# A change to a kernel

A Trainium2 kernel in raw Bass. Each change is traced through the code before it is run; then its result is given, and at the end why.

## The inputs

From the reference program:

~~~python
kernel_name = 'mk_prb_d2_jaxref_r8_40acb0'
~~~

The reference program's inputs, by name, type and shape:

~~~text
L0_attn_x: float32 [4, 512, 128]
L0_attn_W_disp: float32 [128, 256]
L0_attn_W_val: float32 [128, 128]
L0_attn_rel_pos_emb: float32 [64, 16]
L0_attn_W_strain: float32 [16, 16]
L0_attn_W_pos: float32 [16, 16]
L0_attn_W_bond: float32 [16, 1]
L0_attn_W_dmg: float32 [16, 16]
L0_attn_b_dmg: float32 [16]
L0_attn_W_dmg_out: float32 [16, 1]
L0_attn_b_dmg_out: float32 [1]
L0_attn_W_cproj: float32 [128, 128]
L0_ffn_scale: float32 [128]
L0_ffn_gate_w: float32 [16, 128]
L0_ffn_gate_b: float32 [16]
L0_ffn_mlp1_w: float32 [16, 256, 128]
L0_ffn_mlp1_b: float32 [16, 256]
L0_ffn_mlp2_w: float32 [16, 128, 128]
L0_ffn_mlp2_b: float32 [16, 128]
L1_attn_w_qkv: float32 [128, 384]
L1_attn_w_out: float32 [128, 128]
L1_ffn_rw1: float32 [128, 512]
L1_ffn_rb1: float32 [512]
L1_ffn_rw2: float32 [512, 8]
L1_ffn_rb2: float32 [8]
L1_ffn_W1: float32 [8, 128, 512]
L1_ffn_b1: float32 [8, 512]
L1_ffn_W2: float32 [8, 512, 128]
L1_ffn_b2: float32 [8, 128]
~~~

## The kernel

This version passes the check below. Parts that the changes do not touch are left out, as marked.

~~~python
from contextlib import ExitStack
import concourse.bass as bass
from concourse import mybir
F32 = mybir.dt.float32
F32R = mybir.dt.float32r
I32 = mybir.dt.int32
U32 = mybir.dt.uint32
BF16 = mybir.dt.bfloat16
ALU = mybir.AluOpType
ACT = mybir.ActivationFunctionType
AX = mybir.AxisListType
P = 128
B, T, C = 4, 512, 128
NT = T // P
TT = B * NT
H0, BD, HS = 16, 16, 8
WIN = 64
G = 2
HG = H0 // G
PAD = WIN - 1
TP = PAD + T + 1
JQ = WIN // 4
NG = 8
ORDER = (1, 0, 2, 3)
E0, K0, I0 = 16, 4, 128
LIMIT, ALPHA = 7.0, 1.702
H1, HD = 16, 8
HQ = 4
# ... lines 29 to 33 left out
ROWS = 4 * GROUPS * P
# ... lines 35 to 38 left out
RING = 4
WIDE = 3
BLK = 32
SPAN = BLK + WIN - 1
# ... lines 43 to 55 stand in the diff
SCALE1 = float(C) ** -0.5
# ... lines 57 to 63 left out
def chain_of(engine, count):
    def link(instruction):
        engine.wait_ge(count.sem, count.inc(instruction))
# ... lines 67 to 81 stand in the diff
    ctx = ExitStack()
    with ctx:
        def sb(name, shape, dt=F32, where=ctx):
            return where.enter_context(nc.sbuf_tensor(name, shape, dt))
# ... lines 86 to 89 left out
        ident = sb("ident", [P, P])
# ... lines 91 to 101 left out
        with ExitStack() as l0:
            first_layer(nc, t_in, l0, sb, psum, sem, ident, ACC, nhalf, stats, mv, rstd, carried)
# ... lines 104 to 136 left out
def first_layer(nc, t_in, l0, sb, psum, sem, ident, ACC, nhalf, stats, mv, rstd, carried):
    x = t_in["L0_attn_x"].rearrange("b t c -> (b t) c").rearrange("(n p) c -> p n c", p=P)
    attT, wcp, route, b2r, d_zero, _ = carried
    xnT = sb("xnT", [P, B, TP], F32, l0)
    rows = sb("rows", [P, TT, XROW], F32, l0)
# ... lines 142 to 151 left out
    goali = sb("goali", [P, NTILE0], U32, l0)
# ... lines 153 to 158 left out
    index = sb("index", [E0, 32], F32, l0)
# ... lines 160 to 162 left out
    wad = sb("wad", [P, G, 2, P], F32, l0)
    PT = sb("PT", [P, WIN], F32, l0)
    lred = sb("lred", [P, 2, 4, 32], F32, l0)
    mz = sb("mz", [P, JQ, WIN], F32, l0)
    bdmg = sb("bdmg", [P, 1], F32, l0)
    bdo = sb("bdo", [P, 1], F32, l0)
    wval = sb("wval", [P, C], F32, l0)
    lones = sb("lones", [P, 4, 32], F32, l0)
# ... lines 171 to 176 stand in the diff
    d_attn_w, d_gate_w, d_mlp_w = sem("d_attn_w"), sem("d_gate_w"), sem("d_mlp_w")
    xs = nc.dram_tensor("xs", [ROWS, C], F32, kind="Internal").ap()
    carried[-1].append(xs)
    band = nc.dram_tensor("band", [NT, P, 32 * P], F32, kind="Internal").ap()
    xs0 = nc.dram_tensor("xs0", [ROWS0, XROW], F32, kind="Internal").ap()
# ... lines 182 to 198 stand in the diff
        wcol = sb("wcol", [P, 2], F32, su)
        wblk = sb("wblk", [P, 2, HG, BD], F32, su)
        rel = sb("rel", [WIN, BD], F32, su)
        relT = sb("relT", [BD, WIN], F32, su)
# ... lines 203 to 209 left out
        bpart = sb("bpart", [P, 4, P], BF16, su)
# ... lines 211 to 217 stand in the diff
        eq = sb("eq", [P, TT, E0], F32, su)
# ... lines 219 to 224 stand in the diff
        xn_ready, tf_ready = sem("xn_ready"), sem("tf_ready")
# ... lines 226 to 229 left out
        def _(sp):
            for b in range(B):
                sp.dma_start(X[:, NT * b:NT * b + NT, :], x[:, NT * b:NT * b + NT, :]).then_inc(d_x[b], 16)
            with nc.allow_non_contiguous_dma(reason="small weights"):
                sp.dma_start(w1r[:], dram_rows(t_in["L0_ffn_mlp1_w"], 0, [[2 * C, I0], [2 * I0 * C, E0], [1, C]])).then_inc(d_mlp_w, 16)
                sp.dma_start(w2r[:], t_in["L0_ffn_mlp2_w"].rearrange("e h i -> h e i")).then_inc(d_mlp_w, 16)
                sp.dma_start(wval[:], t_in["L0_attn_W_val"]).then_inc(d_small, 16)
                for half in range(2):
                    sp.dma_start(wcp[64 * half:64 * half + 64, :, :],
                                 t_in["L0_attn_W_cproj"].rearrange("(g r) n -> r g n", g=G)).then_inc(d_small, 16)
                sp.dma_start(b2r[:], t_in["L0_ffn_mlp2_b"]).then_inc(d_small, 16)
            sp.wait_ge(small_pool, 3)
            zeros = Z[:, ZQ:JQ, :].rearrange("p q t -> p (q t)")
            flat = xs0.rearrange("(p n) c -> p (n c)", p=P)
# ... lines 244 to 249 stand in the diff
            sp.wait_ge(mlp_sb, 8)
            sp.dma_start(w2d.rearrange("e p c -> p e c"), w2T[:]).then_inc(d_small, 16)
        @block.gpsimd
        def _(pool):
            link = chain_of(pool, s_pool)
            link(pool.memset(ident[:], 0.0))
            pool.affine_select(out=ident[:], in_=ident[:], compare_op=ALU.not_equal, fill=1.0, base=0,
                               pattern=[[-1, P]], channel_multiplier=1).then_inc(small_pool, 1)
            link(pool.memset(nhalf[:], -0.5))
            link(pool.memset(ones8[:], 1.0))
            link(pool.affine_select(out=mask8[:], in_=ones8[:], compare_op=ALU.is_ge, fill=0.0, base=0,
# ... lines 261 to 266 stand in the diff
                                    base=-PAD, pattern=[[1, WIN]], channel_multiplier=1))
# ... lines 268 to 280 left out
            pool.tensor_copy(mt2[:], mt[:].rearrange("t (q j) -> t q j", j=4).unsqueeze(2).to_broadcast([WIN, JQ, 32, 4])
                             ).then_inc(small_pool, 1)
# ... lines 283 to 422 left out
        def _(pe):
            def rows(b):
# ... lines 425 to 487 left out
            pe.wait_ge(small_pool, 4)
# ... lines 489 to 496 left out
    items_reduced, banks_free = sem("items_reduced"), sem("banks_free")
    strain_ready, gelu_done, th_ready = sem("strain_ready"), sem("gelu_done"), sem("th_ready")
    tok_turned, tok_moved, h_ready, xg_ready, sig_ready, s_ready, y_ready, y_used = (
        sem(n) for n in ("moe_turned", "moe_moved", "h_ready", "xg_ready", "sig_ready", "s_ready", "y_ready", "y_used"))
    d_scatter, d_w2, goals_ready = sem("d_scatter0"), sem("d_w2_"), sem("goals_ready")
    d_xl, d_ys, d_w1 = ([sem(f"{what}_{n}_") for n in range(2)] for what in ("d_xl", "d_ys", "d_w1"))
    d_yg = (d_parts, d_w2)
# ... lines 504 to 507 left out
    d_in = [[sem(f"d_band_in{k}_{half}") for half in range(2)] for k in range(NT)]
    band_pe, band_act, band_dve, vw_pe, vw_sb, nd_pe, rc_ready, att_ready = (
        sem(n) for n in ("band_pe", "band_act", "band_dve", "vw_pe", "vw_sb", "nd_pe", "rc_ready", "att_ready"))
    wide_zero, side_pe, side_sb = sem("wide_zero"), sem("side_pe"), sem("side_sb")
# ... lines 512 to 518 stand in the diff
            a = ACC[:, t, :]
            ins = v.scalar_tensor_tensor(out=a, in0=yg[k % 2][:, t, :], scalar=gates0[:, k, t:t + 1], in1=a, op0=ALU.mult, op1=ALU.add)
        ins.then_inc(added, 1)
    def gate_values(pool):
        link = chain_of(pool, s_pool)
        for k in range(K0):
            link(pool.tensor_tensor(gt, key, top[:, :, k:k + 1].to_broadcast([P, TT, E0]), ALU.subtract))
            link(pool.tensor_scalar(gt, gt, 0.0, 1.0, ALU.is_equal, ALU.mult))
            link(pool.tensor_tensor(gt, gt, route[:], ALU.mult))
            for w in (8, 4, 2):
                link(pool.tensor_tensor(gt[:, :, 0:w], gt[:, :, 0:w], gt[:, :, w:2 * w], ALU.add))
# ... lines 530 to 543 stand in the diff
                since = attT[0:E0, 0, 1, 2 * I0:2 * I0 + 2 * NTILE0].rearrange("p (n t) -> p n t", n=2)
                own = attT[0:E0, 0, 1, 2 * I0 + 2 * NTILE0:2 * I0 + 3 * NTILE0]
            rest = ring[:, RING - 1, 0]
            halves = ring[:, RING - 1, 1].bitcast(BF16)
            third = rest.rearrange("p b t -> p (b t)").bitcast(BF16)[:, 0:B * T].rearrange("p (b t) -> p b t", b=B)
            parts = (halves[:, :, 0:T], halves[:, :, T:2 * T], third)
            LG = psum(f"LG{g}", [P, 2, 2, T], lp)
            SD = psum(f"SD{g}", [P, 2, T], lp)
            PH = psum(f"PH{g}", [P, T], lp)
            PY = psum(f"PY{g}", [P, 4, C], lp)
            block = lp.enter_context(nc.Block())
# ... lines 555 to 561 stand in the diff
                    if n >= 2:
                        sp.wait_ge(tok_turned, n - 1)
                        sp.wait_ge(goals_ready, n - 1)
                    sp.dma_start(xl[:, n % 2], xs0[4 * P * n:4 * P * n + 4 * P, :].rearrange("(n p) c -> p n c", p=P)).then_inc(d_xl[n % 2], 16)
                def weights1(n):
                    if n >= 2:
                        sp.wait_ge(h_ready, n - 1)
                    for a in range(4):
                        e = sp.value_load(owneri[0:1, 4 * n + a:4 * n + a + 1], min_val=0, max_val=E0 - 1)
                        sp.dma_start(w1s[:, n % 2, a, :], w1d[bass.ds(e, 1), :, :].rearrange("o p i -> p (o i)")).then_inc(d_w1[n % 2], 16)
                def weights2(n):
                    if n:
                        sp.wait_ge(y_ready, n)
# ... lines 575 to 586 stand in the diff
                                     zeros.rearrange("p q t -> p (q t)").rearrange("p (g r) -> p g r", g=NG)).then_inc(d_zero, 16)
                    flat = xs.rearrange("(p n) c -> p (n c)", p=P)
                    span = GROUPS * 4 * C // 4
                    for i in range(4):
# ... lines 591 to 619 stand in the diff
                def goals(n):
                    pool.wait_ge(d_xl[n % 2], 16 * (n // 2 + 1))
                    slots, pairs = xl[:, n % 2, :, C:C + K0], xl[:, n % 2, :, C + K0:XROW]
# ... lines 623 to 625 left out
                    link(pool.tensor_tensor(match[:, :, 0:2], match[:, :, 0:2], match[:, :, 2:4], ALU.add))
# ... lines 627 to 649 stand in the diff
                                                    bounds_check=ROWS0 - 1, oob_is_err=True).then_inc(d_scatter, 16)
                goals(groups[0])
                for n in groups:
# ... lines 653 to 668 stand in the diff
                    if it > 7:
                        return
# ... lines 671 to 677 stand in the diff
                    v.wait_ge(th_ready, Q0 + q + 1)
                    t0 = first_step(4 * q)
                    zq = Z[:, q, t0:T]
# ... lines 681 to 723 left out
                def move_out(n):
                    if n is not None:
                        v.wait_ge(y_ready, n + 1)
                        if n >= 2:
                            v.wait_ge(d_ys[n % 2], 64 * (n // 2))
# ... lines 729 to 735 stand in the diff
                    item(5, it)
                    move_out(before)
# ... lines 738 to 747 left out
                    move_out(A)
# ... lines 749 to 770 stand in the diff
                glu_out(moe_groups(g, 7)[1])
                move_out(moe_groups(g, 7)[1])
                logits(1, 15)
            @block.scalar
            def _(act):
                def gelu(n, it):
# ... lines 777 to 779 left out
                        return
# ... lines 781 to 787 stand in the diff
                    f = 2 * pe_item(g, it, n)
                    tiles = ring[:, slot, 0, :, t0:T]
                    act.wait_ge(sd_ready, f + 1)
                    act.activation(ring[:, slot, 1, 0:2, t0:T], SD[:, :, t0:T], ACT.Gelu).then_inc(sd_taken, 1)
                    act.activation(tiles, tiles, ACT.Gelu)
                    act.wait_ge(sd_ready, f + 2)
                    act.activation(ring[:, slot, 1, 2:4, t0:T], SD[:, :, t0:T], ACT.Gelu).then_inc(gelu_done, 1)
# ... lines 795 to 801 stand in the diff
                                   bias=bdo[:, 0:1], scale=0.5).then_inc(th_ready, 1)
                def sig(n):
                    if n is not None:
                        act.wait_ge(xg_ready, n + 1)
                        act.activation(t2[:], xg[:], ACT.Tanh, scale=ALPHA / 2).then_inc(sig_ready, 1)
                def body(it):
# ... lines 808 to 816 left out
                    gelu(8, it)
# ... lines 818 to 826 stand in the diff
                    body(it)
            @block.tensor
            def _(pe):
                def reduce(n, it):
# ... lines 831 to 835 left out
                    slot, par, t0 = n % RING, q % 2, first_step(j)
                    if n % 4 == 0:
                        pe.wait_ge(banks_free, Q0 + q + 1)
                    pe.wait_ge(gelu_done, N0 + j + 1)
                    for s in range(2):
                        for b in range(B):
                            mm = pe.matmul(LG[32 * b:32 * b + 32, par, s, t0:T], lred[:, s, n % 4, :], ring[:, slot, s, b, t0:T],
                                           start=(n % 4 == 0), stop=(n % 4 == 3))
                    mm.then_inc(items_reduced, 1)
# ... lines 845 to 863 stand in the diff
                                      start=True, stop=False)
                    for i in range(2):
                        for q in range(4):
                            mm = pe.matmul(SD[32 * q:32 * q + 32, i, t0:T], eyes[0:96, 4, :], DS[0:96, q, 2 * half + i, PAD + t0:PAD + T],
                                           start=False, stop=True)
                    mm.then_inc(sd_ready, 1)
                def count():
# ... lines 871 to 884 left out
                def tables():
                    pe.wait_ge(small_dve, 7)
                    pe.matmul(PYf[:, 2 * P:2 * P + NTILE0], b1r[:, 0:2 * I0:2], own[:], start=True, stop=True)
                    pe.matmul(PYf[0:32, 3 * P:3 * P + NTILE0], index[:], own[:], start=True, stop=True).then_inc(small_pe, 1)
# ... lines 889 to 902 left out
                def expert_out(n):
                    if n is not None:
                        pe.wait_ge(s_ready, n + 1)
                        pe.wait_ge(d_w2, 64 * (n + 1))
                        pe.wait_ge(y_used, n)
                        for a in range(4):
                            mm = pe.matmul(PY[:, a, :], xg[:, P * a:P * a + P], w2s[:, a, :], start=True, stop=True)
                        mm.then_inc(y_ready, 1)
                def body(it):
                    A, B_ = moe_groups(g, it)
# ... lines 913 to 919 stand in the diff
                    strain(5, it, 0)
                    turn(B_)
                    strain(5, it, 1)
# ... lines 923 to 934 left out
                    strain(10, it, 0)
                    strain(10, it, 1)
                if g == 0:
# ... lines 938 to 953 stand in the diff
            rc = Z[:, 0, 0:2 * P].rearrange("p (a t) -> p a t", a=2)
            ZT = psum(f"ZT{g}", [P, JQ, P], sm)
            WB = psum(f"WB{g}", [P, 4, 4, P], sm)
            block = sm.enter_context(nc.Block())
            M0 = NT * g
# ... lines 959 to 962 left out
            def parts_of(k):
                return ((0, HALF), (HALF, NG)) if k == 0 else ((0, NG),)
            def scored(k):
# ... lines 966 to 971 stand in the diff
                if k == 0 and part == 0 or 0 < k < NT - 1:
                    return d_out[k], 16 * (g + 1)
                return d_out[NT - 1], 32 * g + (32 if k else 16)
# ... lines 975 to 979 left out
            def read(engine, k, half, only=None):
                engine.wait_ge(wide_zero, (WIDE + 1) * g + min(k, WIDE - 1) + 1)
                if k >= WIDE:
                    engine.wait_ge(band_pe, 8 * (M0 + k - WIDE + 1))
                for part, (f, l) in enumerate(parts_of(k)):
                    if only not in (None, part):
                        continue
                    engine.wait_ge(*written(k, part))
# ... lines 988 to 1003 stand in the diff
                def write(k):
                    for part, (f, l) in enumerate(parts_of(k)):
# ... lines 1006 to 1011 stand in the diff
# ... lines 1012 to 1015 left out
                if g == G - 1:
                    for k in range(2):
# ... lines 1018 to 1023 stand in the diff
                v.tensor_tensor(zh, zh, mz[:], ALU.add).then_inc(zm_ready, 1)
                def weigh(k):
                    m, par = M0 + k, k % 2
# ... lines 1027 to 1030 left out
                    for f, l in parts_of(k):
                        v.tensor_reduce(mx[:, par, 4 * f:4 * l], zt[:, 4 * f:4 * l], AX.XY, ALU.max).then_inc(mx_ready, 1)
                        v.wait_ge(mx_ready, 5 * g + (k + 1 if k else f // HALF) + 1)
                        v.tensor_tensor(diffs[par][:, 4 * f:4 * l], zt[:, 4 * f:4 * l],
                                        mx[:, par, 4 * f:4 * l].unsqueeze(2).unsqueeze(3).to_broadcast([P, 4 * (l - f), JQ, 4]),
                                        ALU.subtract).then_inc(zs_ready, 1)
                def turn(k):
                    if k == 0:
                        v.wait_ge(ex_ready, 5 * g + 5)
                    for i in range(1, 8, 2):
                        v.wait_ge(band_pe, 8 * (M0 + k) + i + 1)
                        v.tensor_copy(wtT[:, 4 * i:4 * i + 4, :], turned(i)).then_inc(band_dve, 1)
# ... lines 1043 to 1048 left out
                def bias(i):
                    v.wait_ge(side_pe, 2 * i + 2)
                    a = ACC[:, NT * i:NT * i + NT, :]
                    v.tensor_tensor(a, a, WB[:, 2], ALU.add).then_inc(side_sb, 1)
                for k in range(NT):
                    weigh(k)
                if g == G - 1:
                    for k in range(2):
                        add_rows(v, k, 0)
# ... lines 1058 to 1063 stand in the diff
                        bias(k)
# ... lines 1065 to 1069 left out
            def _(act):
                def weigh(k):
                    if k >= 2:
                        for part in range(len(parts_of(k - 2))):
                            act.wait_ge(*written(k - 2, part))
                    for f, l in parts_of(k):
                        act.wait_ge(zs_ready, 5 * g + (k + 1 if k else f // HALF) + 1)
                        act.activation(zs[:, k % 2, f:l].rearrange("p g s n -> p g n s"),
                                       diffs[k % 2].rearrange("p (g n) q j -> p g n (q j)", n=4)[:, f:l], ACT.Exp).then_inc(ex_ready, 1)
# ... lines 1079 to 1085 stand in the diff
                def values(k):
                    m, par = M0 + k, k % 2
# ... lines 1088 to 1094 left out
                def turn(k):
                    if k == 0:
                        act.wait_ge(ex_ready, 5 * g + 5)
                    for i in range(0, 8, 2):
                        act.wait_ge(band_pe, 8 * (M0 + k) + i + 1)
                        act.copy(wtT[:, 4 * i:4 * i + 4, :], turned(i)).then_inc(band_act, 1)
# ... lines 1101 to 1104 left out
                act.wait_ge(wide_zero, (WIDE + 1) * (g + 1))
# ... lines 1106 to 1115 stand in the diff
                    m, ti = M0 + k, ORDER[k]
# ... lines 1117 to 1120 left out
                    for q in range(JQ):
                        mm = pe.transpose(scored(k)[:, q, :], Z[:, q, P * ti:P * ti + P], ident[:])
                    mm.then_inc(zt_ready, 1)
# ... lines 1124 to 1130 stand in the diff
                    for n in range(NT):
                        t = NT * (i // 2) + n
                        if i % 2 == 0:
                            mm = pe.transpose(WB[0:E0, 2, n, :], route[:, t, :], ident[:])
                        else:
                            mm = pe.matmul(WB[:, 2, n, :], rtT[:, n, :], b2r[:], start=True, stop=True)
                    mm.then_inc(side_pe, 1)
# ... lines 1138 to 1145 left out
                def turn(k):
                    m, par = M0 + k, k % WIDE
                    for i in range(8):
                        for part, (f, l) in enumerate(parts_of(k)):
                            if i == f:
                                for half in range(2):
                                    pe.wait_ge(*landed(k, part, half))
                        before = max(4 * m + i // 2 - 1, 0)
# ... lines 1154 to 1160 stand in the diff
                    pe.wait_ge(band_act, 4 * m + 4)
# ... lines 1162 to 1186 left out
                values(0)
# ... lines 1188 to 1201 stand in the diff
    attT, wcp, route, b2r, d_zero, (xs,) = carried
    ys = nc.dram_tensor("ys", [ROWS, C], F32, kind="Internal").ap()
# ... lines 1204 to 1247 left out
    with ExitStack() as su:
# ... lines 1249 to 1275 left out
        def _(pool):
# ... lines 1277 to 1295 left out
            def rows(lo, hi, dst):
# ... lines 1297 to 1372 left out
    KS = sb("KS", [P, 2, HQ, T], F32R, l1)
    QS = sb("QS", [P, 2, HQ, T], F32R, l1)
# ... lines 1375 to 1386 left out
    yo = sb("yo", [P, 2, 4, C], F32, l1)
# ... lines 1388 to 1437 left out
    for s in range(STAGES):
        for n in range(steps[s]):
            both = len(fronts[s]) > 0 and len(backs[s]) > 0
            for k, tasks in ((0, fronts[s]), (1, backs[s])):
                if n < len(tasks):
                    slot = k if both else n % 2
                    if k == 0 and s == 1 and n % 2 and n < START_STEP - 1:
                        slot = 3
# ... lines 1446 to 1463 left out
    def hi_of(b, name):
        slot = slot_of(b, name)
        return hi[slot if slot < 2 else int(name[1])]
    def pairs_of(b, name):
        slot = slot_of(b, name)
        return SS[:, slot, :, :] if slot < 2 else PHh[:].rearrange("p n a t -> p n (a t)")
    def bank_of(b, name):
        slot = slot_of(b, name)
# ... lines 1472 to 1520 left out
    def _(sp):
# ... lines 1522 to 1525 left out
        def store(n):
            sp.wait_ge(y_out, n + 1)
            sp.dma_start(ys[4 * P * n:4 * P * n + 4 * P, :].rearrange("(n p) c -> p n c", p=P), yo[:, n % 2, :, :]).then_inc(d_yo[n % 2], 16)
# ... lines 1529 to 1543 left out
        for kind, n in pieces:
# ... lines 1545 to 1554 left out
        for half in range(2):
# ... lines 1556 to 1560 left out
    def _(pool):
# ... lines 1562 to 1570 left out
        def ranks():
            pool.wait_ge(gate_ready, 1)
            before, tot = counts[:, 0], counts[:, 1]
# ... lines 1574 to 1609 left out
        def slots(k):
# ... lines 1611 to 1615 left out
        def scatter(k):
            for t in range(TT):
                pool.indirect_dma_start(xs[:, :], bass.IndirectOffsetOnAxis(ap=sloti[:, k, t:t + 1], axis=0), XN[:, t, :], None,
                                        bounds_check=ROWS - 1, oob_is_err=True).then_inc(d_scatter, 16)
# ... lines 1620 to 2123 left out
~~~

## The check

Each version is built for the chip and then run in the instruction-level simulator with its race detector on. The run must end, and the outputs must be finite and agree with the reference within bounds. A version can fail by a data race, a semaphore race, a deadlock, NaN or inf, wrong values, a read of memory that it has not written, or a refusal by the build. The simulator fills memory that was never written with NaN and refuses most reads of bytes that still belong to an earlier tile. The race detector takes semaphore waits and drains, with what follows from them, as order. Queue order serves between TensorE's matmuls and transposes, except in the row-tile case below; on another engine it does not order a compute instruction's write after an earlier compute instruction's read, whatever the distance. It also counts as data races, when nothing orders them, two engines on one PSUM bank and 32-partition quadrant, reads included; two matmuls from different row tiles of one tiling mode into one bank and quadrant; and two Pool instructions in which different Q7 cores both read or both write the same 16 partitions, the cores being counted from each operand's start partition. A wait on an engine's compute instruction covers its earlier compute instructions. Most reads of SBUF or PSUM bytes last written under another tensor's name are refused, padding included.

## Change 1, to the kernel above

~~~diff
--- before.py
+++ after.py
@@ -43,13 +43,13 @@
 PE_ITEMS = (1, 2, 4, 5, 7)
 FIRST_PE_ITEMS = (4, 5, 7)
 NPE = len(PE_ITEMS)
-LOOP_PE = 7 * NPE + len(FIRST_PE_ITEMS)
 TILES0 = B * T * K0 // P + E0 - 1
 GROUPS0 = -(-TILES0 // 4)
 NTILE0 = 4 * GROUPS0
 ROWS0 = NTILE0 * P
 ZQ = 12
-MOE_ITS = ((5, 6, 7), (0, 1, 2, 3, 4, 5, 6))
+MOE = ({5: (None, 0), 6: (1, 2), 7: (3, 4)},
+       {**{it: (5 + 2 * it, 6 + 2 * it) for it in range(7)}, 7: (19, None)})
 XROW = C + 2 * K0
 PAIRS0 = B * T * K0
 XZ = -(-NTILE0 * XROW // 2048)
@@ -67,15 +67,13 @@
     return link
 def first_step(j):
     return WIN - 4 - 4 * (j // 4)
-def pe_items(it):
-    return PE_ITEMS if it else FIRST_PE_ITEMS
+def pe_items(g, it):
+    return PE_ITEMS if g or it else FIRST_PE_ITEMS
 def pe_item(g, it, n):
-    return LOOP_PE * g + (NPE * it - NPE + len(FIRST_PE_ITEMS) if it else 0) + pe_items(it).index(n)
+    before = NPE * (8 * g + it) - (NPE - len(FIRST_PE_ITEMS) if g or it else 0)
+    return before + pe_items(g, it).index(n)
 def moe_groups(g, it):
-    if it not in MOE_ITS[g]:
-        return None, None
-    first = 2 * (len(MOE_ITS[0]) * g + MOE_ITS[g].index(it))
-    return first, first + 1
+    return MOE[g].get(it, (None, None))
 def dram_rows(tensor, offset, dims):
     return bass.AP(tensor=tensor.tensor, offset=tensor.offset + offset, ap=dims)
 def build(nc, t_in, out):
@@ -171,6 +169,9 @@
     eyes = sb("eyes", [P, 5, 32], BF16, l0)
     AD = sb("AD", [P, 2, B, TP], F32, l0)
     Z = sb("Z", [P, JQ, T], F32, l0)
+    DSf = sb("DSf", [P, 2 * B * TP], F32, l0)
+    DS = DSf[:].bitcast(BF16).rearrange("p (q b t) -> p q b t", q=4, b=B)
+    yo = rows[:].rearrange("p t x -> p (t x)")[:, 0:8 * C].rearrange("p (a n c) -> p a n c", a=2, n=4)
     d_x = [sem(f"d_x{b}") for b in range(B)]
     ad_pe, ad_sb, d_parts, parts_act, parts_dve = (
         sem(n) for n in ("ad_pe", "ad_sb", "d_parts", "parts_act", "parts_dve"))
@@ -182,17 +183,38 @@
     ys0 = nc.dram_tensor("ys0", [PAIRS0 + ROWS0, C], F32, kind="Internal").ap()
     w1d = nc.dram_tensor("w1d", [E0, P, I0], F32, kind="Internal").ap()
     w2d = nc.dram_tensor("w2d", [E0, P, C], F32, kind="Internal").ap()
+    onesd = nc.dram_tensor("onesd", [3, 4 * B * TP], BF16, kind="Internal").ap()
     d_xs0, d_small = sem("d_xs0"), sem("d_small")
     small_pe, small_act, small_dve, small_pool = sem("small_pe"), sem("small_act"), sem("small_dve"), sem("small_pool")
     s_pool, s_dve = Count(sem("su_pool")), Count(sem("su_dve"))
+    def ones_rows(sp):
+        sp.dma_start(DS[96:99].rearrange("p q b t -> p (q b t)"), onesd[:]).then_inc(d_parts, 16)
+    def clear_edges(pool):
+        pool.memset(DS[0:96, :, :, 0:PAD], 0.0)
+        pool.memset(DS[0:96, :, :, PAD + T:TP], 0.0).then_inc(small_pool, 1)
+    def send_parts(sp, g, parts):
+        sp.wait_ge(small_pool, 5 + g)
+        for n, ready, count in ((0, parts_act, 1), (1, parts_act, 2), (2, parts_dve, 2)):
+            sp.wait_ge(ready, 2 * g + count)
+            for q in range(4):
+                sp.dma_start(DS[32 * n:32 * n + 32, q, :, PAD:PAD + T], parts[n][32 * q:32 * q + 32]).then_inc(d_parts, 16)
+    def strained(v, tile, j, s):
+        t0 = first_step(j)
+        extra = bdmg[:, 0:1] if s else PT[:, j:j + 1]
+        return v.scalar_tensor_tensor(out=tile[:, s, :, t0:T], in0=AD[:, s, :, j + t0:j + T], scalar=extra,
+                                      in1=AD[:, s, :, PAD + t0:PAD + T], op0=ALU.add, op1=ALU.subtract)
+    def store(pool, n):
+        pool.wait_ge(y_used, n + 1)
+        for a in range(4):
+            pool.indirect_dma_start(ys0[:, :], bass.IndirectOffsetOnAxis(ap=goali[:, 4 * n + a:4 * n + a + 1], axis=0), yo[:, n % 2, a, :],
+                                    None, bounds_check=PAIRS0 + ROWS0 - 1, oob_is_err=True).then_inc(d_ys[n % 2], 16)
     with ExitStack() as su:
-        w1T = sb("w1T", [P, E0, I0], F32, su)
-        w2T = sb("w2T", [P, E0, C], F32, su)
         tT = sb("tT", [P, B, T], F32, su)
         X = sb("X", [P, TT, C], F32, su)
         XN = sb("XN", [P, TT, C], F32, su)
         w1r = sb("w1r", [P, E0, C], F32, su)
         w2r = sb("w2r", [P, E0, C], F32, su)
+        mt2 = sb("mt2", [WIN, JQ, 32, 4], F32, su)
         wdisp = sb("wdisp", [P, G, P], F32, su)
         wdispT = sb("wdispT", [P, G, P], F32, su)
         wrep = sb("wrep", [P, 2, BD], F32, su)
@@ -211,7 +233,6 @@
         mask8 = sb("mask8", [P, HG], F32, su)
         ones8 = sb("ones8", [P, HG], F32, su)
         mt = sb("mt", [WIN, WIN], F32, su)
-        mt2 = sb("mt2", [WIN, JQ, 32, 4], F32, su)
         norms = sb("norms", [P, B, 2, NT], F32, su)
         gsc = sb("gsc", [P, TT, E0], F32, su)
         m8 = sb("m8", [P, TT, 8], F32, su)
@@ -219,6 +240,10 @@
         c0 = sb("c0", [P, TT, E0], F32, su)
         c1 = sb("c1", [P, TT, E0], F32, su)
         small = sb("small", [P, 2, TT], F32, su)
+        onesb = sb("onesb", [P, 3 * 4 * B * TP // P], BF16, su)
+        beyond_ring = sb("beyond_ring", [P, 464], F32, su)
+        w1T = sb("w1T", [P, E0, I0], F32, su)
+        w2T = sb("w2T", [P, E0, C], F32, su)
         S = [psum(f"su{i}", [P, 512], su) for i in range(8)]
         block = su.enter_context(nc.Block())
         mv_ready, norm_ready = sem("mv_ready"), sem("norm_ready")
@@ -244,6 +269,9 @@
             for i in range(XZ):
                 w = min(2048, NTILE0 * XROW - 2048 * i)
                 sp.dma_start(flat[:, 2048 * i:2048 * i + w], zeros[:, 0:w]).then_inc(d_xs0, 16)
+            sp.dma_start(onesd.rearrange("r n -> (r n)").rearrange("(p n) -> p n", p=P), onesb[:]).then_inc(d_xs0, 16)
+            sp.wait_ge(d_xs0, 16 * (XZ + 1))
+            ones_rows(sp)
             sp.wait_ge(d_small, 64)
             sp.wait_ge(mlp_sb, 4)
             sp.dma_start(w1d.rearrange("e p i -> p e i"), w1T[:]).then_inc(d_small, 16)
@@ -261,6 +289,7 @@
                                     pattern=[[-BD, HG]], channel_multiplier=1))
             pool.affine_select(out=mask8[:], in_=mask8[:], compare_op=ALU.is_ge, fill=0.0, base=BD - 1,
                                pattern=[[BD, HG]], channel_multiplier=-1).then_inc(small_pool, 1)
+            pool.memset(onesb[:], 1.0)
             pool.memset(Z[:, ZQ:JQ, :], 0.0).then_inc(small_pool, 1)
             pool.wait_ge(small_pool, 3)
             link(pool.affine_select(out=mt[:], in_=Z[0:WIN, ZQ, 0:WIN], compare_op=ALU.is_ge, fill=MASKED,
@@ -512,7 +541,7 @@
     def fetch(sp, k):
         sp.dma_start(yg[k % 2], ys0[B * T * k:B * T * k + B * T, :].rearrange("(n p) c -> p n c", p=P)).then_inc(d_yg[k % 2], 16)
     def add_rows(v, k, half):
-        v.wait_ge(d_yg[k % 2], (192 * G, 64 * GROUPS0)[k % 2] + 16 * (k // 2 + 1))
+        v.wait_ge(d_yg[k % 2], (208 * G, 64 * GROUPS0)[k % 2] + 16 * (k // 2 + 1))
         if k or half:
             v.wait_ge(added, 2 * k + half)
         for t in range(8 * half, 8 * half + 8):
@@ -530,14 +559,12 @@
             link(pool.tensor_tensor(gates0[:, k, :], gt[:, :, 0], gt[:, :, 1], ALU.add))
     for g in range(G):
         with ExitStack() as lp:
+            ring = sb(f"ring{g}", [P, RING, 2, B, T], F32, lp)
             w1s = sb(f"w1s{g}", [P, 2, 4, I0], F32, lp)
             w2s = sb(f"w2s{g}", [P, 4, C], F32, lp)
             xl = sb(f"xl{g}", [P, 2, 4, XROW], F32, lp)
             xsT, t2 = attT[:, G - 1, 0, :], attT[:, G - 1, 1, :]
             xg = sb(f"xg{g}", [P, T], F32, lp)
-            yo = sb(f"yo{g}", [P, 2, 4, C], F32, lp)
-            ring = sb(f"ring{g}", [P, RING, 2, B, T], F32, lp)
-            DS = sb(f"DS{g}", [P, 4, B, TP], BF16, lp)
             if g == 0:
                 tiles_m, tiles_n = attT[0:E0, 0, 0, 2 * P:3 * P], attT[0:E0, 0, 0, 3 * P:3 * P + NTILE0]
                 tiles, held = attT[0:E0, 0, 0, T - 1:T], attT[0:E0, 0, 0, T - 1 - TT:T - 1]
@@ -555,7 +582,7 @@
             N0 = g * WIN
             Q0 = g * JQ
             PYf = PY[:].rearrange("p n c -> p (n c)")
-            groups = [n for it in MOE_ITS[g] for n in moe_groups(g, it)]
+            groups = [n for it in sorted(MOE[g]) for n in MOE[g][it] if n is not None]
             @block.sync
             def _(sp):
                 def tokens(n):
@@ -575,12 +602,13 @@
                     for a in range(4):
                         e = sp.value_load(owneri[0:1, 4 * n + a:4 * n + a + 1], min_val=0, max_val=E0 - 1)
                         sp.dma_start(w2s[:, a, :], w2d[bass.ds(e, 1), :, :].rearrange("o p c -> p (o c)")).then_inc(d_w2, 16)
-                sp.wait_ge(small_pool, 5 + 2 * g)
-                for n, ready, count in ((0, parts_act, 1), (1, parts_act, 2), (2, parts_dve, 2)):
-                    sp.wait_ge(ready, 2 * g + count)
-                    for q in range(4):
-                        sp.dma_start(DS[32 * n:32 * n + 32, q, :, PAD:PAD + T], parts[n][32 * q:32 * q + 32]).then_inc(d_parts, 16)
+                first, end = groups[0], groups[-1] + 1
+                if g:
+                    tokens(first)
+                    tokens(first + 1)
+                    weights1(first)
                 if g == 0:
+                    send_parts(sp, 0, parts)
                     zeros = Z[:, ZQ:JQ, :]
                     for par in range(NT):
                         sp.dma_start(band[par].rearrange("p (g r) -> p g r", g=NG)[:, :, 4 * WIN:],
@@ -591,29 +619,20 @@
                         sp.dma_start(flat[:, span * i:span * i + span], zeros.rearrange("p q t -> p (q t)")[:, 0:span]).then_inc(d_zero, 16)
                     sp.wait_ge(d_small, 96)
                     sp.wait_ge(small_dve, 8)
-                first, end = groups[0], groups[-1] + 1
-                weights1(first)
+                if g == 0:
+                    weights1(first)
                 weights1(first + 1)
                 weights2(first)
                 if g == 0:
                     sp.wait_ge(d_scatter, 16 * TT * K0)
-                tokens(first)
-                tokens(first + 1)
-                for n in range(first, end, 2):
-                    if n > first:
-                        weights2(n)
+                    tokens(first)
+                    tokens(first + 1)
+                for n in groups:
                     if n + 2 < end:
                         weights1(n + 2)
                         tokens(n + 2)
-                        weights1(n + 3)
-                    weights2(n + 1)
-                    if n + 2 < end:
-                        tokens(n + 3)
-                for n in range(2):
-                    sp.wait_ge(d_ys[n], 64 * (end // 2))
-                if g == G - 1:
-                    fetch(sp, 0)
-                    fetch(sp, 1)
+                    if n + 1 < end:
+                        weights2(n + 1)
             @block.gpsimd
             def _(pool):
                 link = chain_of(pool, s_pool)
@@ -627,23 +646,16 @@
                     link(pool.tensor_tensor(goal[:], match[:, :, 0], match[:, :, 1], ALU.add))
                     link(pool.tensor_tensor(goal[:], goal[:], spare[:, 4 * n:4 * n + 4], ALU.add))
                     pool.tensor_copy(goali[:, 4 * n:4 * n + 4], goal[:]).then_inc(goals_ready, 1)
-                def store(n):
-                    pool.wait_ge(y_used, n + 1)
-                    for a in range(4):
-                        pool.indirect_dma_start(ys0[:, :], bass.IndirectOffsetOnAxis(ap=goali[:, 4 * n + a:4 * n + a + 1], axis=0), yo[:, n % 2, a, :],
-                                                None, bounds_check=PAIRS0 + ROWS0 - 1, oob_is_err=True).then_inc(d_ys[n % 2], 16)
                 if g == 0:
                     pool.sem_inc(items_reduced, RING)
                     pool.sem_inc(banks_free, 2)
-                pool.memset(DS[0:96, :, :, 0:PAD], 0.0)
-                pool.memset(DS[0:96, :, :, PAD + T:TP], 0.0).then_inc(small_pool, 1)
-                pool.memset(DS[96:99], 1.0).then_inc(small_pool, 1)
-                pool.wait_ge(small_pool, 6 + 2 * g)
+                    clear_edges(pool)
+                pool.wait_ge(small_pool, 5 + g)
                 for q in range(JQ - 1 if g else ZQ):
                     pool.memset(Z[:, q, 0:first_step(4 * q)], 0.0)
                 if g == 0:
                     pool.wait_ge(small_dve, 6)
-                    pool.wait_ge(d_xs0, 16 * XZ)
+                    pool.wait_ge(d_xs0, 16 * (XZ + 1))
                     for t in range(TT):
                         for k in range(K0):
                             pool.indirect_dma_start(xs0[:, :], bass.IndirectOffsetOnAxis(ap=sloti[:, t, k:k + 1], axis=0), rows[:, t, :], None,
@@ -653,16 +665,13 @@
                     if n < groups[-1]:
                         goals(n + 1)
                     pool.wait_ge(goals_ready, n + 1)
-                    store(n)
+                    if g or n < groups[-1]:
+                        store(pool, n)
             @block.vector
             def _(v):
                 link = chain_of(v, s_dve)
                 def strain(n, j, s):
-                    slot, t0 = n % RING, first_step(j)
-                    extra = bdmg[:, 0:1] if s else PT[:, j:j + 1]
-                    return v.scalar_tensor_tensor(out=ring[:, slot, s, :, t0:T], in0=AD[:, s, :, j + t0:j + T],
-                                                  scalar=extra, in1=AD[:, s, :, PAD + t0:PAD + T],
-                                                  op0=ALU.add, op1=ALU.subtract)
+                    return strained(v, ring[:, n % RING], j, s)
                 def item(n, it):
                     if n >= 8:
                         n, it = n - 8, it + 1
@@ -671,7 +680,7 @@
                     j = 8 * it + n
                     v.wait_ge(items_reduced, N0 + j + 1)
                     ins = strain(n, j, 0)
-                    if n not in pe_items(it):
+                    if n not in pe_items(g, it):
                         ins = strain(n, j, 1)
                     ins.then_inc(strain_ready, 1)
                 def logits(par, q):
@@ -729,7 +738,7 @@
                         v.tensor_copy(yo[:, n % 2], PY[:]).then_inc(y_used, 1)
                 def body(it):
                     A, B_ = moe_groups(g, it)
-                    before = moe_groups(g, it - 1)[1]
+                    before = moe_groups(g, it - 1)[1] if it else None
                     move_in(A)
                     glu_out(before)
                     item(4, it)
@@ -749,22 +758,21 @@
                     logits(0, 2 * it)
                     item(10, it)
                     item(11, it)
-                v.wait_ge(items_reduced, N0 + 1)
-                strain(0, 0, 0)
-                v.wait_ge(parts_act, 2 * g + 1)
-                v.tensor_tensor(rest, AD[:, 1, :, PAD:PAD + T], parts[0], ALU.subtract).then_inc(parts_dve, 1)
                 if g == 0:
+                    v.wait_ge(items_reduced, 1)
+                    strain(0, 0, 0)
+                    v.wait_ge(parts_act, 1)
+                    v.tensor_tensor(rest, AD[:, 1, :, PAD:PAD + T], parts[0], ALU.subtract).then_inc(parts_dve, 1)
                     expert_tiles()
-                strain(0, 0, 1).then_inc(strain_ready, 1)
-                if g == 0:
+                    strain(0, 0, 1).then_inc(strain_ready, 1)
                     token_slots()
-                v.wait_ge(parts_act, 2 * g + 2)
-                v.tensor_tensor(parts[2], rest, parts[1], ALU.subtract).then_inc(parts_dve, 1)
+                    v.wait_ge(parts_act, 2)
+                    v.tensor_tensor(parts[2], rest, parts[1], ALU.subtract).then_inc(parts_dve, 1)
                 item(1, 0)
                 if g == 0:
                     tile_tables()
                 item(2, 0)
-                v.wait_ge(d_parts, 192 * (g + 1))
+                v.wait_ge(d_parts, 208 * (g + 1))
                 item(3, 0)
                 for it in range(8):
                     body(it)
@@ -781,7 +789,7 @@
                     j, slot = 8 * it + n, n % RING
                     t0 = first_step(j)
                     act.wait_ge(strain_ready, N0 + j + 1)
-                    if n not in pe_items(it):
+                    if n not in pe_items(g, it):
                         tiles = ring[:, slot, :, :, t0:T]
                         act.activation(tiles, tiles, ACT.Gelu).then_inc(gelu_done, 1)
                         return
@@ -795,7 +803,7 @@
                 def tanh(par, q):
                     act.wait_ge(items_reduced, RING + N0 + 4 * q + 4)
                     if (g, q) == (0, ZQ):
-                        act.wait_ge(d_xs0, 16 * XZ)
+                        act.wait_ge(d_xs0, 16 * (XZ + 1))
                         act.wait_ge(d_zero, 128)
                     t0 = first_step(4 * q)
                     act.activation(Z[:, q, t0:T], LG[:, par, 1, t0:T], ACT.Tanh,
@@ -818,9 +826,10 @@
                     gelu(9, it)
                     sig(B_)
                     tanh(1, 2 * it + 1)
-                act.copy(parts[0], AD[:, 1, :, PAD:PAD + T]).then_inc(parts_act, 1)
-                act.wait_ge(parts_dve, 2 * g + 1)
-                act.copy(parts[1], rest).then_inc(parts_act, 1)
+                if g == 0:
+                    act.copy(parts[0], AD[:, 1, :, PAD:PAD + T]).then_inc(parts_act, 1)
+                    act.wait_ge(parts_dve, 1)
+                    act.copy(parts[1], rest).then_inc(parts_act, 1)
                 gelu(0, 0)
                 gelu(1, 0)
                 for it in range(8):
@@ -845,19 +854,19 @@
                 def strain(n, it, half):
                     if n >= 8:
                         n, it = n - 8, it + 1
-                    if it > 7 or n not in pe_items(it):
+                    if it > 7 or n not in pe_items(g, it):
                         return
                     j = 8 * it + n
                     t0 = first_step(j)
                     if half:
                         pe.wait_ge(sd_taken, pe_item(g, it, n) + 1)
-                    elif n != pe_items(it)[0]:
-                        pe.wait_ge(gelu_done, N0 + 8 * it + pe_items(it)[pe_items(it).index(n) - 1] + 1)
+                    elif n != pe_items(g, it)[0]:
+                        pe.wait_ge(gelu_done, N0 + 8 * it + pe_items(g, it)[pe_items(g, it).index(n) - 1] + 1)
                     elif it:
                         pe.wait_ge(gelu_done, N0 + 8 * it - 8 + PE_ITEMS[-1] + 1)
-                    if n == FIRST_PE_ITEMS[0] and it == 0 and half == 0:
-                        pe.wait_ge(small_pool, 6 + 2 * g)
-                        pe.wait_ge(d_parts, 192 * (g + 1))
+                    if n == pe_items(g, 0)[0] and it == 0 and half == 0:
+                        pe.wait_ge(small_pool, 5 + g)
+                        pe.wait_ge(d_parts, 208 * (g + 1))
                     for i in range(2):
                         for q in range(4):
                             pe.matmul(SD[32 * q:32 * q + 32, i, t0:T], eyes[0:99, q, :], DS[0:99, q, 2 * half + i, j + t0:j + T],
@@ -913,7 +922,7 @@
                     reduce(1, it)
                     hidden(A)
                     strain(4, it, 0)
-                    expert_out(moe_groups(g, it - 1)[1])
+                    expert_out(moe_groups(g, it - 1)[1] if it else None)
                     reduce(2, it)
                     strain(4, it, 1)
                     reduce(3, it)
@@ -938,16 +947,26 @@
                     count()
                     starts()
                     tables()
+                strain(1, 0, 0)
+                strain(1, 0, 1)
                 reduce(0, 0)
                 turn(moe_groups(g, 0)[0])
+                strain(2, 0, 0)
+                strain(2, 0, 1)
                 for it in range(8):
                     body(it)
                 expert_out(moe_groups(g, 7)[1])
         with ExitStack() as sm:
+            two = sb(f"wide{g}", [P, 2, NG, P, 4], F32, sm)
+            wide = (two[:, 1], DSf[:, 0:NG * P * 4].rearrange("p (g r n) -> p g r n", g=NG, r=P), two[:, 0])
             vp = sb(f"vp{g}", [P, 2, 8, HG, 32], F32, sm)
             zs = sb(f"zs{g}", [P, 2, NG, WIN, 4], F32, sm)
+            first_item = two[:, 0].rearrange("p g r n -> p (g r n)").rearrange("p (s b t) -> p s b t", s=2, b=B)
+            rest = zs[:, 0].rearrange("p g s n -> p (g s n)").rearrange("p (b t) -> p b t", b=B)
+            halves = zs[:, 1].rearrange("p g s n -> p (g s n)").bitcast(BF16).rearrange("p (b t) -> p b t", b=B)
+            third = zs[:, 0].rearrange("p g s n -> p (g s n)").bitcast(BF16)[:, 0:B * T].rearrange("p (b t) -> p b t", b=B)
+            parts = (halves[:, :, 0:T], halves[:, :, T:2 * T], third)
             rtT = chosen_key[0:E0].rearrange("p a t e -> p (a t e)").rearrange("p (n t) -> p n t", n=NT)
-            wide = sb(f"wide{g}", [P, WIDE, NG, P, 4], F32, sm)
             wtT = sb(f"wtT{g}", [P, 32, P], F32, sm)
             diffs = [wtT[:, 16 * n:16 * n + 16, :].rearrange("p a t -> p (a t)").rearrange("p (n q j) -> p n q j", n=32, j=4) for n in range(2)]
             mx = sb(f"mx{g}", [P, 2, 32], F32, sm)
@@ -966,6 +985,8 @@
                 return WF if k % 2 else ZT[:]
             def turned(i):
                 return banks[i % 4]
+            def sides(k):
+                return (((0,), (1, 2, 3)), ((4,), ()), ((5,), (6,)), ((7,), ()))[k] if g == 0 else ((2 * k,), (2 * k + 1,))
             def summed(k):
                 return ZT[:, 8:12, :] if k % 2 else WB[:, 3]
             def written(k, part):
@@ -988,16 +1009,20 @@
                     for s0 in range(0, 64, BLK):
                         r0 = 64 * half + s0
                         rows = dram_rows(band, (k * P + r0) * 32 * P + 4 * P * f, [[32 * P - 4, BLK], [4 * P, l - f], [1, 4 * SPAN]])
-                        engine.dma_start(wide[r0:r0 + BLK, k % WIDE, f:l, s0:s0 + SPAN, :].rearrange("r g s n -> r g (s n)"), rows
+                        engine.dma_start(wide[k % WIDE][r0:r0 + BLK, f:l, s0:s0 + SPAN, :].rearrange("r g s n -> r g (s n)"), rows
                                          ).then_inc(landed(k, part, half)[0], 16)
             @block.gpsimd
             def _(pool):
+                if g == 0:
+                    store(pool, MOE[0][7][1])
                 for n in range(WIDE):
-                    pool.memset(wide[:, n], 0.0).then_inc(wide_zero, 1)
+                    pool.memset(wide[n], 0.0).then_inc(wide_zero, 1)
                 pool.memset(vp[:], 0.0).then_inc(wide_zero, 1)
                 for k in range(NT):
                     read(pool, k, 1)
                 if g == 0:
+                    pool.wait_ge(band_pe, 8 * (M0 + 2))
+                    clear_edges(pool)
                     gate_values(pool)
             @block.sync
             def _(sp):
@@ -1006,6 +1031,11 @@
                         sp.wait_ge(ex_ready, 5 * g + (k + 2 if k else part + 1))
                         sp.dma_start(band[k].rearrange("p (g r) -> p g r", g=NG)[:, f:l, 0:4 * WIN],
                                      zs[:, k % 2, f:l].rearrange("p g s n -> p g (s n)")).then_inc(written(k, part)[0], 16)
+                if g == G - 1:
+                    for n in range(2):
+                        sp.wait_ge(d_ys[n], 32 * GROUPS0)
+                    fetch(sp, 0)
+                    fetch(sp, 1)
                 write(0)
                 read(sp, 0, 0, 0)
                 write(1)
@@ -1018,6 +1048,10 @@
                         sp.wait_ge(added, 2 * k + 2)
                         fetch(sp, k + 2)
                 read(sp, NT - 1, 0)
+                if g == 0:
+                    sp.wait_ge(band_pe, 8 * (M0 + 2))
+                    ones_rows(sp)
+                    send_parts(sp, 1, parts)
             @block.vector
             def _(v):
                 zh = Z[:, :, 0:WIN]
@@ -1058,6 +1092,16 @@
                         add_rows(v, k, 1)
                 for k in range(NT):
                     turn(k)
+                    if (g, k) == (0, 1):
+                        v.wait_ge(parts_act, 3)
+                        v.tensor_tensor(rest, AD[:, 1, :, PAD:PAD + T], parts[0], ALU.subtract).then_inc(parts_dve, 1)
+                    if (g, k) == (0, 2):
+                        v.wait_ge(parts_act, 4)
+                        v.tensor_tensor(parts[2], rest, parts[1], ALU.subtract).then_inc(parts_dve, 1)
+                    if (g, k) == (0, 3):
+                        strained(v, first_item, 0, 1)
+                        v.wait_ge(ad_sb, 16)
+                        strained(v, first_item, 0, 0).then_inc(strain_ready, 1)
                     divide(k)
                     if g == G - 1:
                         v.wait_ge(added, 2 * max(k, 1) + 2)
@@ -1079,7 +1123,7 @@
                 def side(i):
                     if g < G - 1:
                         act.wait_ge(ad_pe, 8 + i + 1)
-                        act.copy(AD[:, i // 4, i % 4, PAD:PAD + T], WB[:, 2].rearrange("p n t -> p (n t)")).then_inc(ad_sb, 1)
+                        act.copy(AD[:, 1 - i // 4, i % 4, PAD:PAD + T], WB[:, 2].rearrange("p n t -> p (n t)")).then_inc(ad_sb, 1)
                     elif i % 2 == 0:
                         act.wait_ge(side_pe, i + 1)
                         act.copy(rtT, WB[0:E0, 2]).then_inc(side_sb, 1)
@@ -1106,10 +1150,19 @@
                 values(0)
                 for k in range(NT):
                     turn(k)
-                    side(2 * k)
+                    for i in sides(k)[0]:
+                        side(i)
                     if k + 1 < NT:
                         values(k + 1)
-                    side(2 * k + 1)
+                    if (g, k) == (0, 1):
+                        act.wait_ge(ad_sb, 12)
+                        for n in (NT - 2, NT - 1):
+                            act.wait_ge(*written(n, 0))
+                        act.copy(parts[0], AD[:, 1, :, PAD:PAD + T]).then_inc(parts_act, 1)
+                        act.wait_ge(parts_dve, 3)
+                        act.copy(parts[1], rest).then_inc(parts_act, 1)
+                    for i in sides(k)[1]:
+                        side(i)
             @block.tensor
             def _(pe):
                 def weigh(k):
@@ -1124,7 +1177,7 @@
                 def side(i):
                     if g < G - 1:
                         pe.wait_ge(ad_sb, 8 + i)
-                        pe.matmul(WB[:, 2].rearrange("p n t -> p (n t)"), wad[:, 1, i // 4, :], xnT[:, i % 4, PAD:PAD + T],
+                        pe.matmul(WB[:, 2].rearrange("p n t -> p (n t)"), wad[:, 1, 1 - i // 4, :], xnT[:, i % 4, PAD:PAD + T],
                                   start=True, stop=True).then_inc(ad_pe, 1)
                         return
                     pe.wait_ge(side_sb, i)
@@ -1154,7 +1207,7 @@
                         if before:
                             pe.wait_ge(band_dve if i % 2 else band_act, before)
                         for n in range(4):
-                            mm = pe.transpose(turned(i)[:, n, :], wide[:, par, i, :, n], ident[:])
+                            mm = pe.transpose(turned(i)[:, n, :], wide[par][:, i, :, n], ident[:])
                         mm.then_inc(band_pe, 1)
                 def gather(k):
                     m, par = M0 + k, k % 2
@@ -1188,14 +1241,16 @@
                 pe.wait_ge(zs_ready, 5 * g + 5)
                 keep_busy(pe, ZT[:, 0, :], ident, 20)
                 for k in range(NT):
-                    if k == 1:
+                    if k == 1 and g == G - 1:
                         keep_busy(pe, ZT[:, 0, :], ident, 12)
                     turn(k)
-                    side(2 * k)
+                    for i in sides(k)[0]:
+                        side(i)
                     if k + 1 < NT:
                         values(k + 1)
                     gather(k)
-                    side(2 * k + 1)
+                    for i in sides(k)[1]:
+                        side(i)
                 if g == G - 1:
                     keep_busy(pe, ZT[:, 0, :], ident, 7)
 def second_layer(nc, t_in, out, l1, sb, psum, sem, ident, ACC, nhalf, stats, mv, rstd, carried):
~~~

### Trace

1. The diff, in order.
- Constants: `MOE` gives groups 0..4 to g=0 and 5..19 to g=1. `pe_items(g, it)` gains g.
- `DSf`/`DS` move to the whole layer, and `yo` becomes a view of `rows`.
- Setup: new DRAM `onesd`, helpers `ones_rows`, `clear_edges`, `send_parts`, `strained` and `store`. `w1T`/`w2T` and `mt2` move, and `onesb` and `beyond_ring` are new.
- Sync: `onesd` is written and `d_xs0` becomes XZ+1. `add_rows` counts 208*G.
- Loop scope: `ring{g}` is allocated first, while `yo` and `DS` leave. The sync order of weights and tokens changes.
- Pool: `store(4)` leaves the g=0 loop. `small_pool` becomes 5+g.
- Vector and ACT: item 0 and the parts are computed in the loop block for g=0 only.
- PE: `strain(1,0,*)` and `strain(2,0,*)` are new before the loop.
- Softmax scope: `two`, `wide`, `first_item`, the parts in `zs`, `sides`, AD order flipped to `1 - i // 4`, and the g=1 parts and item 0 computed in the g=0 softmax block.

2. Group counts. TILES0 = 4*512*4/128 + 15 = 79, so GROUPS0 = 20. `MOE` covers 0..4, then 5..18, then 19: all 20. `d_ys[n]` ends at 64*10 = 640, which equals `32 * GROUPS0`. The weight loads bring `d_w2` to 64*20 = 1280. Both agree.

3. `d_parts`. `ones_rows` adds 16 and `send_parts` adds 12*16 = 192, so 208 per g and 416 before `fetch(sp, 0)` adds 16. This agrees with `208 * G`. `small_pool` has 4 increments in setup, 5 after the first `clear_edges` and 6 after the second; the waits at `5 + g` agree.

4. Does the g=0 sync order deadlock? Loop n=0 issues `weights1(2)` (h_ready 1), `tokens(2)` (tok_turned 1, goals_ready 1), then `weights2(1)` (y_ready 1). `turn(2)` in body 6 follows `expert_out(0)`, and the tokens for 2 were sent before the sync engine waits for y_ready. n=1 needs h_ready 2, tok_turned 2 and goals_ready 2; goals(1) precedes store(0) on Pool. n=2 needs goals_ready 3, and goals(2) follows store(0), which needs only y_used 1. n=3 sends only `weights2(4)` at y_ready 4. No cycle appears in the printed lines.

5. Is `yo` over `rows` safe? `rows` feeds the scatter; sync waits `d_scatter, 16 * TT * K0` before any tokens, and a copy into `yo` follows from tokens through y_ready. The name stays `rows`. `store(4)` runs in the softmax block after y_used 5; group 6's copy into slot 0 waits d_ys[0] ≥ 192, which includes groups 0, 2 and 4. Closed.

6. `wide[1]` over `DSf`: 8*128*4 = 4096 of 4608 floats, in bounds. Slot 1 serves only k=1. `clear_edges` and `ones_rows` in the g=0 softmax block wait band_pe ≥ 16, which is turn(1) finished. `send_parts` waits `small_pool` 6, then parts_act 3, 4 and parts_dve 4. `DS` has the same tensor name throughout. The matmul in g=1 waits `d_parts` 416 and `small_pool` 6. Closed.

7. The parts in `zs`. ACT at (0, 1) waits `ad_sb` 12 (sides 0..3, now s=1) and `written` for k=2 and 3, so the stores out of `zs` are over. Vector at (0, 1) waits parts_act 3, ACT waits parts_dve 3, and Vector at (0, 2) waits parts_act 4. The sync engine's `write(3)` and `read` do not depend on these, so the chain moves.

8. Item 0 of g=1. At (0, 3) Vector runs `strained(v, first_item, 0, 1)` and then the s=0 half after `ad_sb` 16, adding to `strain_ready` (64 → 65). turn(3) on Vector has already waited band_pe past 24, so `wide[2]`, which is `two[:, 0]`, has no reader left. The write itself is ordered.

9. Who reads these bytes, and by what name? `first_item` is a view of `two`, whose tensor is `wide0`, in the scope `sm` of g=0. The g=1 loop opens a new scope and allocates `ring = sb(f"ring{g}", ...)` first: `ring1`. `two` was also first in its scope, so 2*4*512 = 4096 floats of `two[:, 0]` coincide with ring slot 0, if the allocator stacks. In g=1 the Vector block now does `strain(0, 0, ...)` only under `if g == 0`; its first write is `item(1, 0)`, into slot 1.
ACT in g=1 runs `gelu(0, 0)`: it waits `strain_ready, N0 + j + 1` = 65, already met; 0 is not in PE_ITEMS, so `act.activation(tiles, tiles, ACT.Gelu)` reads `ring[:, 0, :, :, 60:512]`.

10. Is there any write under `ring1` to slot 0 before this? Item 4 uses slot 0, but later, after `items_reduced` advances. In SBUF, Pool in g=1 writes only `Z` and the goals' buffers; sync writes `xl`, `w1s` and `w2s`. `rest`, `halves` and `third` in the loop scope are views of slot 3. So none writes it. The bytes were last written under `wide0`, and the check refuses most reads of bytes last written under another tensor's name. Had the allocator put `ring1` elsewhere, the bytes would lack item 0 altogether. Either placement ends in a refused read or unwritten data.

11. Remaining places. SD in g=1: `strain(1,0,0)` is the first use, and `strain(2,0,0)` waits gelu_done N0+2. `sides` on PE and ACT pair in the same order 0..7. In space, the loop scope sheds `DS` and `yo` while the layer gains `DSf`, a net fall; `wide` sheds one third to `DSf`. The setup scope grows by about 20 KiB, and its total cannot be formed from the printed lines. Lines deciding the exact tail of `w1T` against the ring are left out; the in-flight stores of `w1T`/`w2T` are covered for `w1s` and `w2s` by the sync wait `d_small, 96`.

12. Weighing. Up to the end of the g=0 softmax, the orders checked above rest mostly on printed waits. The item-0 handover from `wide0` to `ring1` is met on every schedule, at ACT's first gelu in g=1. A race in unprinted lines or a setup scope that does not fit is only possible. The forecast is a refused read.

Verdict before the run: it reads memory that it has not written, or goes out of bounds (chance of passing: 6 in 100).

### Result

The version read memory that it had not written, or went out of bounds.

~~~text
RuntimeError: Attempt to read data for sbuf tensor ring1 (id: 90) accessed memory that's potentially conflicting with
  - wide0 (line 83, 
~~~

## Trying a fix

Steps 9 and 10 found this fault: ring1 in the message is the g=1 loop's ring, and wide0 is the tensor under `two`, where `first_item` was written. A repair must keep item 0 under one tensor name across both scopes. The message is cut after line 83.

~~~diff
--- before.py
+++ after.py
@@ -558,7 +558,10 @@
                 link(pool.tensor_tensor(gt[:, :, 0:w], gt[:, :, 0:w], gt[:, :, w:2 * w], ALU.add))
             link(pool.tensor_tensor(gates0[:, k, :], gt[:, :, 0], gt[:, :, 1], ALU.add))
+    head = sb("ring_head", [P, 2 * 2 * B * T], F32, l0)
+    head_slots = head[:].rearrange("p (a s b t) -> p a s b t", a=2, s=2, b=B)
     for g in range(G):
         with ExitStack() as lp:
-            ring = sb(f"ring{g}", [P, RING, 2, B, T], F32, lp)
+            tail = sb(f"ring{g}", [P, RING - 2, 2, B, T], F32, lp)
+            ring = (head_slots[:, 0], head_slots[:, 1], tail[:, 0], tail[:, 1])
             w1s = sb(f"w1s{g}", [P, 2, 4, I0], F32, lp)
             w2s = sb(f"w2s{g}", [P, 4, C], F32, lp)
@@ -571,6 +574,6 @@
                 since = attT[0:E0, 0, 1, 2 * I0:2 * I0 + 2 * NTILE0].rearrange("p (n t) -> p n t", n=2)
                 own = attT[0:E0, 0, 1, 2 * I0 + 2 * NTILE0:2 * I0 + 3 * NTILE0]
-            rest = ring[:, RING - 1, 0]
-            halves = ring[:, RING - 1, 1].bitcast(BF16)
+            rest = ring[RING - 1][:, 0]
+            halves = ring[RING - 1][:, 1].bitcast(BF16)
             third = rest.rearrange("p b t -> p (b t)").bitcast(BF16)[:, 0:B * T].rearrange("p (b t) -> p b t", b=B)
             parts = (halves[:, :, 0:T], halves[:, :, T:2 * T], third)
@@ -672,5 +675,5 @@
                 link = chain_of(v, s_dve)
                 def strain(n, j, s):
-                    return strained(v, ring[:, n % RING], j, s)
+                    return strained(v, ring[n % RING], j, s)
                 def item(n, it):
                     if n >= 8:
@@ -791,14 +794,14 @@
                     act.wait_ge(strain_ready, N0 + j + 1)
                     if n not in pe_items(g, it):
-                        tiles = ring[:, slot, :, :, t0:T]
+                        tiles = ring[slot][:, :, :, t0:T]
                         act.activation(tiles, tiles, ACT.Gelu).then_inc(gelu_done, 1)
                         return
                     f = 2 * pe_item(g, it, n)
-                    tiles = ring[:, slot, 0, :, t0:T]
+                    tiles = ring[slot][:, 0, :, t0:T]
                     act.wait_ge(sd_ready, f + 1)
-                    act.activation(ring[:, slot, 1, 0:2, t0:T], SD[:, :, t0:T], ACT.Gelu).then_inc(sd_taken, 1)
+                    act.activation(ring[slot][:, 1, 0:2, t0:T], SD[:, :, t0:T], ACT.Gelu).then_inc(sd_taken, 1)
                     act.activation(tiles, tiles, ACT.Gelu)
                     act.wait_ge(sd_ready, f + 2)
-                    act.activation(ring[:, slot, 1, 2:4, t0:T], SD[:, :, t0:T], ACT.Gelu).then_inc(gelu_done, 1)
+                    act.activation(ring[slot][:, 1, 2:4, t0:T], SD[:, :, t0:T], ACT.Gelu).then_inc(gelu_done, 1)
                 def tanh(par, q):
                     act.wait_ge(items_reduced, RING + N0 + 4 * q + 4)
@@ -849,5 +852,5 @@
                     for s in range(2):
                         for b in range(B):
-                            mm = pe.matmul(LG[32 * b:32 * b + 32, par, s, t0:T], lred[:, s, n % 4, :], ring[:, slot, s, b, t0:T],
+                            mm = pe.matmul(LG[32 * b:32 * b + 32, par, s, t0:T], lred[:, s, n % 4, :], ring[slot][:, s, b, t0:T],
                                            start=(n % 4 == 0), stop=(n % 4 == 3))
                     mm.then_inc(items_reduced, 1)
@@ -958,5 +961,5 @@
                 expert_out(moe_groups(g, 7)[1])
         with ExitStack() as sm:
-            two = sb(f"wide{g}", [P, 2, NG, P, 4], F32, sm)
+            two = head[:].rearrange("p (a g r n) -> p a g r n", a=2, g=NG, r=P)
             wide = (two[:, 1], DSf[:, 0:NG * P * 4].rearrange("p (g r n) -> p g r n", g=NG, r=P), two[:, 0])
             vp = sb(f"vp{g}", [P, 2, 8, HG, 32], F32, sm)
~~~

Ring slots 0 and 1 and `two` become views of one `ring_head`, 8192 floats, so ACT reads item 0 under the name that Vector wrote. It is allocated after the setup scope closes, and each later scope sheds the same 32 KiB, so the totals stay level. `strain_ready` 65 still orders the handover. The remaining risks are a left-out line that indexes `ring` the old way, and a later fault in g=1 that the refused read hid; both seem smaller than the chance of passing. Chance of passing: 78 in 100.

The patched version passed the check.

The pass confirms the one-name handover, and that no left-out line needed the old `ring` indexing, which the try had guessed. The patch removes the refused read and keeps the early item 0. If the old addresses matched, as is very likely, it changes nothing that a chip would compute and only quiets the check. "A repair must keep item 0 under one tensor name across both scopes" is too strong: a strain in the g=1 loop in place of the early one would also end the refused read, though it would give up the early item 0 (not run). The patched version was not run on a chip.

## Why change 1 failed

The deciding rule is the check's: most reads of bytes last written under another tensor's name are refused, whatever the semaphores order. Before the change Vector ran `strain(0, 0, 0)` and `strain(0, 0, 1)` in the loop block of both passes, so each pass wrote slot 0 under its own ring's name before the Gelu read it.

Both old tensors are the first in their scopes, so the addresses very likely match and the semaphore orders the pair. A chip would then read the right data, and only the checker objects (not run). The patch also ends the reliance on placement.

The trace in hindsight. The forecast was right. Steps 9 and 10 decided it, and both hold. Step 9's "if the allocator stacks" was a guess; the message confirms that the two tensors overlap, though it prints no offsets. Step 4 leaned on left-out lines of the PE body, and step 11 on an unprinted space total. That the first run reached `ring1` settles that the build fits. The races beyond that point were not settled by the failure; the patched version leaves every semaphore line as it was, and its pass shows that the check finds none there.

To carry over. When a change hands data from one allocation scope to the next by placing two tensors at the same address, check under which tensor name the bytes were last written, because this check refuses most reads under another name even when the order and the address are right.
